# A change to a kernel

A Trainium2 kernel in raw Bass. Each change is traced through the code before it is run; then its result is given, and at the end why.

## The inputs

From the reference program:

~~~python
kernel_name = 'mk_adj_resnorm_d2_adj_r2_2f964a'
~~~

The reference program's inputs, by name, type and shape:

~~~text
x: float32 [4096, 128]
adj: float32 [4096, 4096]
L0_gnn_gat_W: float32 [3, 128, 128]
L0_gnn_gat_a: float32 [3, 256, 1]
L0_gnn_edge_Wih: float32 [384, 128]
L0_gnn_edge_Whh: float32 [384, 128]
L0_gnn_edge_bih: float32 [384]
L0_gnn_edge_bhh: float32 [384]
L0_gnn_node_Wih: float32 [384, 128]
L0_gnn_node_Whh: float32 [384, 128]
L0_gnn_node_bih: float32 [384]
L0_gnn_node_bhh: float32 [384]
L1_gnn_W_proj: float32 [128, 128]
L1_gnn_b_proj: float32 [128]
L1_gnn_W_gcn: float32 [128, 128]
L1_gnn_b_gcn: float32 [128]
~~~

## The kernel

This version passes the check below. Parts that the changes do not touch are left out, as marked.

~~~python
import math
from contextlib import ExitStack
import concourse.bass as bass
from concourse import mybir
ALU = mybir.AluOpType
ACT = mybir.ActivationFunctionType
AX_X = mybir.AxisListType.X
F32 = mybir.dt.float32
F32R = mybir.dt.float32r
BF16 = mybir.dt.bfloat16
I32 = mybir.dt.int32
P = 128
N = 4096
H = 128
HEADS = 3
NB = N // P
CHUNK = 4
CW = CHUNK * P
NCHUNK = NB // CHUNK
GRP = 8
NGRP = NB // GRP
QUARTER = N // 4
PIECE = 4
PW = PIECE * CW
NPIECE = NB // PIECE
NPIECES = NCHUNK * NPIECE
RING = 5
ALPHA = 0.2
NEG_INF = -9000000000000000.0
TOPK = 350
EPS = 1e-5
NPART = 3
NUV = 2 * HEADS
NST = 1 + NPART * NUV
ROWS = 32
LEVELS = 14
NLEV = HEADS * LEVELS
SPAN = 112.0
TOP = 57.0
SCORE_MAX = 65536.0
TINY = 1e-30
F8 = mybir.dt.float8e4
NE = 1 + HEADS
LOWEST = -3.0e38
KINDS = ("edge", "node")
SCRATCH = {
    "e_signed": (NUV, N),
    "ns_t": (P, N),
    "r_den": (HEADS, N),
    "y_t": (NB, P, HEADS * P),
    "adj_top_t": (NB, P, N),
    "shifts": (NCHUNK, 2 * HEADS * CHUNK, P),
}
class Mem:
    def __init__(self, nc, ctx, tag=""):
        self.nc, self.ctx, self.tag = nc, ctx, tag
    def sb(self, name, shape, dt=F32):
        return self.ctx.enter_context(self.nc.sbuf_tensor(self.tag + name, shape, dt))
    def ps(self, name, shape, dt=F32):
        return self.ctx.enter_context(self.nc.psum_tensor(self.tag + name, shape, dt))
def piece_of(n):
    c, g = divmod(n, NPIECE)
    return c, (g + {0: 1, NCHUNK - 1: NCHUNK - 1}.get(c, 0)) % NPIECE
def load_piece(engine, dram, pieces, loaded, n):
    c, g = piece_of(n)
    engine.dma_start(pieces[:, n % RING, :, :], dram["adj_c"][c, :, g * PIECE:(g + 1) * PIECE, :]).then_inc(loaded[n % RING], 16)
def loads_of(n):
    return 16 * (n // RING + (1 if n % RING else 0))
def wait_piece(engine, loaded, cleared, n):
    c, g = piece_of(n)
    if g == c:
        engine.wait_ge(cleared, CHUNK * (c + 1))
    else:
        engine.wait_ge(loaded[n % RING], loads_of(n))
# ... lines 75 to 80 stand in the diff
    def view(dims, dt=F32):
        nonlocal at
        n = math.prod(dims.values()) // (2 if dt == BF16 else 1)
        words, at = flat[:, 0, at:at + n], at + n
        names = list(dims)
        return (words if dt == F32 else words.bitcast(dt)).rearrange(f"p ({' '.join(names)}) -> p {' '.join(names)}", **dims)
    tables = {n: view({"t": NB, "h": HEADS}) for n in ("lev", "ref", "dist", "value")}
    tables["value_parts"] = view({"s": NPART, "t": NB, "h": HEADS}, BF16)
    tables["one_hot"] = view({"t": NB, "h": HEADS, "l": LEVELS}, BF16)
    tables["table"], tables["base"] = view({"h": HEADS, "l": LEVELS}), view({"h": HEADS})
    tables["minus_e"] = view({"t": NB, "h": NE})
    tables["top_col"], tables["back_col"] = view({"a": 1}), view({"a": 1})
    tables["parts"] = flat[:, RING - 1, 0:NPART * NB * NLEV // 2].bitcast(BF16).rearrange("p (t s h l) -> p t s h l", s=NPART, h=HEADS, l=LEVELS)
    return tables
def last_ns_in(ring):
    c = NCHUNK - 1
    return ring[:, SUMS_SLOT + c // PIECE, c % PIECE, :]
def support_phase(nc, sem, dram, keep):
    w_ready, x_t_ready, const_ready = sem("a_w"), sem("a_x_t"), sem("a_const")
    x_ready = [sem(f"a_x{s}") for s in range(RING)]
    exps, parts_made, small = sem("a_exps"), sem("a_parts"), sem("a_small")
    loaded = [sem(f"a_loaded{s}") for s in range(RING)]
    first_loaded = [sem(f"a_first_loaded{j}") for j in range(PIECE)]
    folded, folded_out, uv_done, uv_out, split = (sem("a_" + n) for n in ("folded", "folded_out", "uv_done", "uv_out", "split"))
    filled, cleared, masked, signed, ns_done, ns_out, pos_done, prod_out = (
        sem("a_" + n) for n in ("filled", "cleared", "masked", "signed", "ns_done", "ns_out", "pos_done", "prod_out"))
    e_sum, e_step, e_made, e_turned, ranged = (sem("a_" + n) for n in ("e_sum", "e_step", "e_made", "e_turned", "ranged"))
    flag_step, totals, topped, top_set, e_kept = (sem("a_" + n) for n in ("flag_step", "totals", "topped", "top_set", "e_kept"))
    uv_t_done, uv_t_out = sem("a_uv_t_done"), sem("a_uv_t_out")
    ns_stored = keep["ns_stored"]
    with ExitStack() as ctx:
        m = Mem(nc, ctx)
        pieces, x_t, last_ns = keep["ring"], keep["flat"][:, ES_AT:ES_AT + N], last_ns_in(keep["ring"])
        w_t = m.sb("w_t", [P, HEADS, H])
        a_sb = m.sb("a_sb", [P, HEADS, 2])
        w6 = m.sb("w6", [P, ROWS])
        uv = m.sb("uv", [P, NB, NUV])
        score, limits = m.sb("score", [P, NE]), m.sb("limits", [NE, 3])
        signs = m.sb("signs", [P, PW], F8)
        below_zero = m.sb("below_zero", [P, NPIECES])
        below = m.sb("below", [P, 1])
        prod_sb = [m.sb(f"prod_sb{b}", [P, CW]) for b in range(2)]
        ns_sb = [m.sb(f"ns_sb{b}", [P, CW]) for b in range(2)]
        e_scl = m.sb("e_scl", [NE, CW])
        e_sb = [m.sb(f"e_sb{b}", [NE, CW]) for b in range(2)]
        tops, lows = m.sb("tops", [NE, NCHUNK]), m.sb("lows", [NE, NCHUNK])
        found, held = m.sb("found", [NE, 3]), m.sb("held", [NE, 3])
        low, all_held = m.sb("low", [NE, 1]), m.sb("all_held", [NE, 1])
        top_diag, wide_ones = m.sb("top_diag", [NE, NE]), m.sb("wide_ones", [NE, P])
        safe = m.sb("safe", [1, 2])
        ns_ps = [m.ps(f"ns_ps{b}", [P, CW]) for b in range(2)]
        pos_ps = [m.ps(f"pos_ps{b}", [P, CW]) for b in range(2)]
        e_ps, e_t_ps, uv_ps, end_ps = (m.ps(n, [P, CW]) for n in ("e_ps", "e_t_ps", "uv_ps", "end_ps"))
        w6_ps = end_ps[:, 0:NUV]
        uv_turned = [t[:, :].rearrange("p (r q j) -> p r q j", q=CHUNK, j=ROWS) for t in (uv_ps, end_ps)]
        x_sb, uv_parts, ident, off_diag, ones, mask = (keep[k] for k in ("x_sb", "uv_parts", "ident", "off_diag", "ones", "mask"))
        e_cols, levels = keep["e_cols"], keep["levels"]
        table, base, top_col, back_col, lev, ref, dist, value, value_parts, one_hot, parts, minus_e = (
            keep["tables"][k] for k in ("table", "base", "top_col", "back_col", "lev", "ref", "dist", "value", "value_parts", "one_hot",
                                        "parts", "minus_e"))
        offsets, index = levels[:, 0:NLEV].rearrange("p (h l) -> p h l", h=HEADS), levels[:, 2 * NLEV:2 * NLEV + LEVELS]
        part = [uv_parts[:, :, 1 + k * NUV:1 + (k + 1) * NUV] for k in range(NPART)]
        block = ctx.enter_context(nc.Block())
        @block.sync
        def _(sp):
            for n in range(NPIECE):
                tiles = slice((n + 1) % NPIECE * PIECE, ((n + 1) % NPIECE + 1) * PIECE)
                if n >= RING:
# ... lines 149 to 155 stand in the diff
                    for j in range(PIECE):
                        sp.dma_start(pieces[:, 0, j, :], dram["adj_c"][0, :, PIECE + j, :]).then_inc(first_loaded[j], 16)
                if n == UV_AFTER:
                    sp.dma_start(x_t, dram["x_t"]).then_inc(x_t_ready, 16)
            for n in range(NPIECE, NPIECES):
                sp.wait_ge(masked, n - RING + 1)
                sp.wait_ge(signed, n - RING + 1)
                sp.wait_ge(ns_done, n - RING + 1)
                load_piece(sp, dram, pieces, loaded, n)
        @block.gpsimd
        def _(pool):
            pool.wait_ge(const_ready, 80)
            for n in range(NPIECES):
                c, g = piece_of(n)
                if g != c:
                    continue
                pool.wait_ge(loaded[n % RING], loads_of(n))
                for r in range(CHUNK):
                    one = pieces[:, n % RING, r, r * P:(r + 1) * P]
                    nc.gpsimd.tensor_tensor(one, one, off_diag[:, :], ALU.mult).then_inc(cleared, 1)
        @block.scalar
        def _(act):
            def count_below(n):
                if n:
                    wait_piece(act, loaded, cleared, n)
                if n:
                    act.wait_ge(signed, n)
                nc.scalar.activation(signs[:, :], pieces[:, n % RING, :, :].rearrange("p k n -> p (k n)"), ACT.Relu, scale=-1.0, saturate=False,
                                     accum_out=below_zero[:, n:n + 1]).then_inc(signed, 1)
            def ns_take_out(c):
                b, out = c % 2, ns_sb[c % 2][:, :] if c < NCHUNK - 1 else last_ns
                act.wait_ge(ns_done, NPIECE * (c + 1))
                if c == NCHUNK - 1:
                    act.wait_ge(masked, NPIECES)
                    act.wait_ge(signed, NPIECES)
                elif c >= 2:
                    act.wait_ge(ns_stored[b], 16 * (c // 2))
                nc.scalar.copy(out, ns_ps[b][:, :]).then_inc(ns_out, 1)
                act.wait_ge(ns_out, c + 1)
                act.dma_start(dram["ns_t"][:, c * CW:(c + 1) * CW], out).then_inc(ns_stored[b], 16)
            def pos_take_out(c):
                act.wait_ge(pos_done, c + 1)
# ... lines 198 to 203 stand in the diff
            act.dma_start(w_t[:, :, :], dram["gat_W_t"].rearrange("h g f -> g h f")).then_inc(w_ready, 16)
            act.dma_start(a_sb[:, :, :], dram["gat_a"]).then_inc(w_ready, 16)
            act.dma_start(ident[:, :], dram["ident"]).then_inc(const_ready, 16)
            act.dma_start(score[:, :], dram["score"]).then_inc(const_ready, 16)
            act.dma_start(limits[:, :], dram["limits"]).then_inc(const_ready, 16)
            act.dma_start(keep["levels"][:, :], dram["levels"]).then_inc(const_ready, 16)
            for n in range(NPIECES):
                count_below(n)
                c, g = divmod(n, NPIECE)
                if c and g == 0:
                    ns_take_out(c - 1)
                if c and g == 2:
                    pos_take_out(c - 1)
            pos_take_out(NCHUNK - 1)
            act.wait_ge(small, 11)
            nc.scalar.activation(value[:, :, :], dist[:, :, :], ACT.Exp, bias=top_col[:, :]).then_inc(exps, 1)
            act.wait_ge(e_kept, 2)
            nc.scalar.mul(minus_e[:, :, :], keep["e_cols"][:, :, :], -1.0).then_inc(exps, 1)
            act.wait_ge(ns_stored[0], 16 * (NCHUNK // 2))
            act.wait_ge(ns_stored[1], 16 * (NCHUNK // 2 - 1))
            ns_take_out(NCHUNK - 1)
        @block.vector
        def _(dve):
            nc.vector.memset(ones[:, :], 1.0).then_inc(filled, 1)
            nc.vector.memset(wide_ones[:, :], 1.0).then_inc(filled, 1)
            nc.vector.memset(uv_parts[:, :, :], 0.0).then_inc(filled, 1)
            nc.vector.memset(w6[:, :], 0.0).then_inc(folded_out, 1)
            dve.wait_ge(filled, 3)
            nc.vector.memset(uv_parts[:, :, 0:1], 1.0).then_inc(filled, 1)
            def make_mask(n):
                c, g = piece_of(n)
                if n:
                    wait_piece(dve, loaded, cleared, n)
                else:
                    for j in range(PIECE):
                        dve.wait_ge(first_loaded[j], 16)
                nc.vector.tensor_scalar(mask[:, c, g * PIECE:(g + 1) * PIECE, :], pieces[:, n % RING, :, :], 0.0, None, ALU.is_gt, saturate=False
                                        ).then_inc(masked, 1)
            def cut(tiles):
                n = tiles.stop - tiles.start
                nc.vector.tensor_tensor(one_hot[:, tiles, :, :], lev[:, tiles, :].unsqueeze(3).broadcast_to([P, n, HEADS, LEVELS]),
                                        index.unsqueeze(1).unsqueeze(1).broadcast_to([P, n, HEADS, LEVELS]), ALU.is_equal
                                        ).then_inc(parts_made, 1)
            def make_e(c):
                e = e_sb[c % 2]
                dve.wait_ge(e_sum, c + 1)
                if c:
                    dve.wait_ge(e_made, c)
                nc.vector.tensor_scalar(e_scl[:, :], e_ps[0:NE, :], ALPHA, None, ALU.mult).then_inc(e_step, 1)
                dve.wait_ge(e_step, c + 1)
                if c >= 2:
                    dve.wait_ge(e_turned, c - 1)
                    dve.wait_ge(ranged, 2 * (c - 1))
                nc.vector.tensor_tensor(e[:, :], e_ps[0:NE, :], e_scl[:, :], ALU.max).then_inc(e_made, 1)
                dve.wait_ge(e_made, c + 1)
                nc.vector.tensor_reduce(tops[:, c:c + 1], e[:, :], AX_X, ALU.max).then_inc(ranged, 1)
                nc.vector.tensor_reduce(lows[:, c:c + 1], e[:, :], AX_X, ALU.min).then_inc(ranged, 1)
            for n in range(MASKS_FIRST):
                make_mask(n)
                if n == UV_AFTER - 2:
                    dve.wait_ge(folded, 1)
                    dve.wait_ge(folded_out, 1)
                    nc.vector.tensor_copy(w6[:, 0:NUV], w6_ps).then_inc(folded_out, 1)
                if n == UV_AFTER:
                    dve.wait_ge(uv_t_done, 1)
                    for b in range(2):
                        nc.vector.tensor_copy(prod_sb[b][:, :], pos_ps[b][:, :]).then_inc(uv_t_out, 1)
            dve.wait_ge(uv_done, 1)
            for b in range(2):
                tiles = uv[:, b * NB // 2:(b + 1) * NB // 2, :].rearrange("p (q r) j -> p r q j", r=CHUNK)
                nc.vector.tensor_copy(tiles, uv_turned[b][:, :, :, 0:NUV]).then_inc(uv_out, 1)
            dve.wait_ge(uv_out, 2)
            dve.wait_ge(filled, 4)
            for k in range(NPART):
                nc.vector.tensor_copy(part[k], uv[:, :, :]).then_inc(split, 1)
                dve.wait_ge(split, 2 * k + 1)
                if k < NPART - 1:
                    nc.vector.tensor_tensor(uv[:, :, :], uv[:, :, :], part[k], ALU.subtract).then_inc(split, 1)
                    dve.wait_ge(split, 2 * k + 2)
            for n in range(MASKS_FIRST, NPIECES):
# ... lines 284 to 311 left out
            top = keep["e_max"][:, 1:NE].unsqueeze(1).broadcast_to([P, NB, HEADS])
            nc.vector.tensor_tensor(table[:, :, :], offsets, keep["e_max"][:, 1:NE].unsqueeze(2).broadcast_to([P, HEADS, LEVELS]), ALU.add
                                    ).then_inc(small, 1)
            nc.vector.tensor_scalar(base[:, :], keep["e_max"][:, 1:NE], TOP - SPAN * (LEVELS + 0.5), None, ALU.add).then_inc(small, 1)
            nc.vector.memset(top_col[:, :], TOP).then_inc(small, 1)
            nc.vector.memset(back_col[:, :], MARGIN - TOP).then_inc(small, 1)
            nc.vector.tensor_tensor(dist[:, :, :], top, e, ALU.subtract).then_inc(small, 1)
            dve.wait_ge(small, 5)
            nc.vector.tensor_scalar(lev[:, :, :], dist[:, :, :], 1.0 / SPAN, -0.5, ALU.mult, ALU.add).then_inc(small, 1)
            dve.wait_ge(small, 6)
            nc.vector.tensor_scalar(lev[:, :, :], lev[:, :, :], ROUND, None, ALU.add).then_inc(small, 1)
            dve.wait_ge(small, 7)
            nc.vector.tensor_scalar(lev[:, :, :], lev[:, :, :], -ROUND, 0.0, ALU.add, ALU.max).then_inc(small, 1)
            dve.wait_ge(small, 8)
            nc.vector.tensor_scalar(ref[:, :, :], lev[:, :, :], -SPAN, TOP - 0.5 * SPAN, ALU.mult, ALU.add).then_inc(small, 1)
            dve.wait_ge(small, 9)
            nc.vector.tensor_tensor(ref[:, :, :], ref[:, :, :], top, ALU.add).then_inc(small, 1)
            dve.wait_ge(small, 10)
            nc.vector.tensor_tensor(dist[:, :, :], e, ref[:, :, :], ALU.subtract).then_inc(small, 1)
            halves = [slice(0, NB // 2), slice(NB // 2, NB)]
            cut(halves[0])
            cut(halves[1])
            dve.wait_ge(exps, 1)
            for s in range(NPART):
                nc.vector.tensor_copy(value_parts[:, s, :, :], value[:, :, :]).then_inc(small, 1)
                dve.wait_ge(small, 12 + 2 * s)
                if s < NPART - 1:
                    nc.vector.tensor_tensor(value[:, :, :], value[:, :, :], value_parts[:, s, :, :], ALU.subtract).then_inc(small, 1)
                    dve.wait_ge(small, 13 + 2 * s)
            dve.wait_ge(parts_made, 2)
            for tiles in halves:
                n = tiles.stop - tiles.start
                for s in range(NPART):
                    nc.vector.tensor_tensor(parts[:, tiles, s, :, :], one_hot[:, tiles, :, :],
                                            value_parts[:, s, tiles, :].unsqueeze(3).broadcast_to([P, n, HEADS, LEVELS]), ALU.mult
                                            ).then_inc(parts_made, 1)
            dve.wait_ge(totals, 1)
            nc.vector.tensor_scalar(safe[:, 0:1], uv_ps[0:1, 0:1], 0.0, None, ALU.is_le).then_inc(flag_step, 1)
            nc.vector.tensor_scalar(safe[:, 1:2], uv_ps[0:1, 1:2], 3.0 * NE, None, ALU.is_ge).then_inc(flag_step, 1)
            dve.wait_ge(flag_step, 9)
            nc.vector.tensor_tensor(keep["flags"][0:1, 0:1], safe[:, 0:1], safe[:, 1:2], ALU.mult)
            nc.vector.tensor_copy(keep["flags"][0:1, 1:2], held[0:1, 1:2])
        @block.tensor
        def _(pe):
            def ns_products(n, first=0, end=PIECE):
                c, g = piece_of(n)
                at = n % NPIECE
                if at == 0 and first == 0 and c >= 2:
                    pe.wait_ge(ns_out, c - 1)
                if n:
                    wait_piece(pe, loaded, cleared, n)
                for j in range(first, end):
                    if n == 0:
                        pe.wait_ge(first_loaded[j], 16)
                    mm = nc.tensor.matmul(ns_ps[c % 2][:, :], x_sb[:, g * PIECE + j, :], pieces[:, n % RING, j, :], start=at == 0 and j == 0,
                                          stop=at == NPIECE - 1 and j == PIECE - 1)
                if end == PIECE:
                    mm.then_inc(ns_done, 1)
            def pos_products(c, first=0, end=NPIECE):
                pe.wait_ge(masked, NPIECE * c + end)
                if c == 0:
                    pe.wait_ge(split, 2 * NPART - 1)
                if c >= 2:
                    pe.wait_ge(prod_out, c - 1)
                for i in range(first * PIECE, end * PIECE):
                    q, k = i % CHUNK, piece_of(NPIECE * c + i // PIECE)[1] * PIECE + i % PIECE
                    mm = nc.tensor.matmul(pos_ps[c % 2][q * ROWS:(q + 1) * ROWS, :], uv_parts[:, k, :], mask[:, c, k, :],
                                          start=i < CHUNK, stop=i >= NB - CHUNK)
                if end == NPIECE:
                    mm.then_inc(pos_done, 1)
            def sum_e(c):
                pe.wait_ge(prod_out, c + 1)
                if c:
                    pe.wait_ge(e_made, c)
                else:
                    pe.wait_ge(const_ready, 80)
                nc.tensor.matmul(e_ps[0:NE, :], score[:, :], prod_sb[c % 2][:, :], start=True, stop=True).then_inc(e_sum, 1)
            def turn_e(c):
                pe.wait_ge(e_made, c + 1)
                for r in range(CHUNK):
# ... lines 392 to 399 stand in the diff
                    for h in range(HEADS):
                        last = nc.tensor.matmul(w6_ps[:, 2 * h:2 * h + 2], w_t[:, h, :], a_sb[:, h, :], start=True, stop=True)
                    last.then_inc(folded, 1)
            pe.wait_ge(folded_out, 2)
            pe.wait_ge(x_t_ready, 16)
            for c in range(NCHUNK):
                q = c % CHUNK
                last = nc.tensor.matmul(pos_ps[c // CHUNK][q * ROWS:(q + 1) * ROWS, :], w6[:, :], x_t[:, c * CW:(c + 1) * CW], start=True, stop=True)
            last.then_inc(uv_t_done, 1)
            for n in range(UV_AFTER + 1, NPIECE + 1):
                ns_products(n)
            pe.wait_ge(uv_t_out, 2)
            pe.wait_ge(const_ready, 80)
            for b in range(2):
                for r in range(CHUNK):
                    last = nc.tensor.transpose((uv_ps, end_ps)[b][:, r * P:(r + 1) * P], prod_sb[b][:, r * P:(r + 1) * P], ident[:, :])
            last.then_inc(uv_done, 1)
            end = NCHUNK - 1
            for c in range(1, NCHUNK):
                for g in range(NPIECE if c < end else LAST_EARLY):
                    if c > 1 or g:
                        ns_products(NPIECE * c + g)
                    if g == (1 if c > 1 else 2):
                        pos_products(c - 1)
                    if g == (3 if c < end else 2):
                        sum_e(c - 1)
                    if g == 6:
                        turn_e(c - 1)
            pos_products(end, 0, NPIECE - 1)
            turn_e(end - 1)
            at = NPIECE * end + LAST_EARLY
            ns_products(at, 0, 1)
            pos_products(end, NPIECE - 1)
            ns_products(at, 1, 2)
            sum_e(end)
            ns_products(at, 2)
            turn_e(end)
            ns_products(at + 1, 0, 1)
            pe.wait_ge(filled, 4)
            pe.wait_ge(top_set, 1)
            nc.tensor.matmul(end_ps[:, NE:2 * NE], wide_ones[:, :], top_diag[:, :], start=True, stop=True).then_inc(topped, 1)
            ns_products(at + 1, 1)
            ns_products(at + 2)
            pe.wait_ge(flag_step, 7)
            nc.tensor.matmul(uv_ps[0:1, 1:2], all_held[:, :], ones[0:NE, :], start=True, stop=True)
            nc.tensor.matmul(uv_ps[0:1, 0:1], below[:, :], ones[:, :], start=True, stop=True).then_inc(totals, 1)
            ns_products(NPIECE * end + LAST_EARLY + 3)
def signed_scores_phase(nc, sem, dram, keep):
    loaded = [sem("m_loaded0"), sem("m_loaded1")]
    cleared, masked, mask_free = sem("m_cleared"), sem("m_masked"), sem("m_mask_free")
    products_out = sem("m_products_out")
    e_sum, e_step, e_out = sem("m_e_sum"), sem("m_e_step"), sem("m_e_out")
    sel_loaded = sem("m_sel_loaded")
    e_stored = [sem("m_e_stored0"), sem("m_e_stored1")]
    with ExitStack() as ctx:
        m = Mem(nc, ctx)
        a_t = [m.sb(f"m_a_t{b}", [P, CHUNK, N]) for b in range(2)]
        pos = [m.sb(f"m_pos{b}", [P, CHUNK, GRP * P], BF16) for b in range(2)]
        neg = [m.sb(f"m_neg{b}", [P, CHUNK, GRP * P], BF16) for b in range(2)]
        prod_sb = [m.sb(f"m_prod_sb{b}", [P, 2, CW]) for b in range(2)]
        e_scl = m.sb("m_e_scl", [NUV, CW])
        e_sb = [m.sb(f"m_e_sb{b}", [NUV, CW]) for b in range(2)]
        pos_ps = [m.ps(f"m_pos_ps{b}", [P, CW]) for b in range(2)]
        neg_ps = [m.ps(f"m_neg_ps{b}", [P, CW]) for b in range(2)]
        e_ps = m.ps("m_e_ps", [P, CW])
        sel = m.sb("sel", [P, 2, NUV])
        uv_parts, off_diag = keep["uv_parts"], keep["off_diag"]
        block = ctx.enter_context(nc.Block())
        @block.sync
        def _(sp):
            def load(b, c):
                for r in range(CHUNK):
                    sp.dma_start(a_t[b][:, r, :],
                                 dram["adj_t"][bass.ds(c * CHUNK + r, 1), :, :].rearrange("a p n -> p (a n)")
                                 ).then_inc(loaded[b], 16)
            sp.wait_ge(keep["ns_stored"][1], 16 * (NCHUNK // 2))
            sp.dma_start(sel[:, :, :], dram["sel"]).then_inc(sel_loaded, 16)
            for b in range(2):
                load(b, b)
            with sp.Fori(0, NCHUNK // 2 - 1) as i:
# ... lines 480 to 491 left out
        def _(dve):
# ... lines 493 to 495 left out
            with dve.Fori(0, NCHUNK // 2) as i:
                for b in range(2):
# ... lines 498 to 505 left out
                    nc.vector.tensor_scalar(e_scl[:, :], e_ps[0:NUV, :], ALPHA, None, ALU.mult).then_inc(e_step, 1)
                    dve.wait_ge(e_step, c + 1)
                    dve.wait_ge(e_stored[b], 16 * (i + 1))
                    nc.vector.tensor_tensor(e_sb[b][:, :], e_ps[0:NUV, :], e_scl[:, :], ALU.max).then_inc(e_out, 1)
        @block.tensor
        def _(pe):
            pe.sem_inc(mask_free, 2)
            pe.wait_ge(sel_loaded, 16)
            with pe.Fori(0, NCHUNK // 2) as i:
                for b in range(2):
                    c = 2 * i + b
                    pe.wait_ge(products_out, 2 * (c + 1))
                    for g in range(NGRP):
                        pe.wait_ge(masked, NGRP * c + g + 1)
                        for j in range(GRP):
                            k = g * GRP + j
                            cols = slice(j * P, (j + 1) * P)
                            first, last = k == 0, k == NB - 1
                            nc.tensor.matmul(pos_ps[b][0:NST, :].rearrange("p (r n) -> p r n", n=P), uv_parts[:, k, 0:NST],
                                             pos[g % 2][:, :, cols], start=first, stop=last)
                            mm = nc.tensor.matmul(neg_ps[b][0:NST, :].rearrange("p (r n) -> p r n", n=P), uv_parts[:, k, 0:NST],
# ... lines 527 to 530 left out
                    nc.tensor.matmul(e_ps[0:NUV, :], sel[:, 0, :], prod_sb[b][:, 0, :], start=True, stop=False)
                    nc.tensor.matmul(e_ps[0:NUV, :], sel[:, 1, :], prod_sb[b][:, 1, :], start=False, stop=True
# ... lines 533 to 560 left out
    before = (b - 1) % parities
    return u + NUNIT - max(v for v in range(NUNIT) if slot_of(v, before) == slot_of(u, b))
def signed_attention_phase(nc, sem, dram, keep):
# ... lines 564 to 575 left out
    with ExitStack() as ctx:
# ... lines 577 to 593 left out
        x_sb, ident, den = keep["x_sb"], keep["ident"], keep["den"]
# ... lines 595 to 624 left out
        def _(act):
# ... lines 626 to 628 left out
            def make_bias(t, b, more=True):
                for k in range(4):
                    piece = slice(k * QUARTER, (k + 1) * QUARTER)
# ... lines 632 to 718 left out
        def _(pe):
# ... lines 720 to 729 left out
            def products(t, b, y, u):
                pe.wait_ge(scaled, NUNIT * t + u + 1 + ahead)
                for j in range(UNIT):
                    k = UNIT * u + j
                    mm = nc.tensor.matmul(y_ps[y][:, 0:HEADS * P], x_sb[:, k, :], s_t[u % S_SLOTS][:, j, :],
# ... lines 735 to 793 left out
def tail_programs(nc, sem, dram, keep, banks, m):
# ... lines 795 to 806 left out
    ring, flat, ident, diag, es, x1 = (keep[k] for k in ("ring", "flat", "ident", "diag", "es", "x_sb"))
# ... lines 808 to 814 left out
    buf = {name: ring[:, BUFFER_SLOTS[i // PIECE], i % PIECE, :] for i, name in enumerate(BUFFERS)}
# ... lines 816 to 829 left out
    def rows(c):
        return slice(c * CHUNK, (c + 1) * CHUNK)
    def part_rows(i):
        c, q, end = END_PARTS[i]
        return slice(c * CHUNK + q, c * CHUNK + end)
# ... lines 835 to 874 left out
    def sync_tail(sp):
        def load_unit(u):
            c, g = divmod(u, NPIECE)
            sp.dma_start(piece(u).rearrange("p (k n) -> p k n", n=CW), dram["adj_c"][c, :, g * PIECE:(g + 1) * PIECE, :]
# ... lines 879 to 995 left out
    def vector_tail(dve):
# ... lines 997 to 1039 left out
        def add_x1(i):
            tiles, (c, q, end) = part_rows(i), END_PARTS[i]
            dve.wait_ge(turned2, i + 1)
            nc.vector.tensor_tensor(x1[:, tiles, :], back_ps[i % 2][:, q * P:end * P].rearrange("p (r f) -> p r f", f=H), x1[:, tiles, :], ALU.add
                                    ).then_inc(y2_done, 1)
            dve.wait_ge(y2_done, i + 1)
            center(i, x1[:, tiles, :], mean2[:, tiles], centered2)
        def finish_y(i):
            tiles = part_rows(i)
            dve.wait_ge(squared2, tiles.stop)
            if i < ROOT_ON_ACT:
                t, v, out, at = newton2[:, tiles], var2[:, tiles], root2[:, tiles], ROOT_STEPS * i
                nc.vector.tensor_scalar(t, square_sums2[:, tiles], 1.0 / H, EPS, ALU.mult, ALU.add).then_inc(rooted2, 1)
                nc.vector.tensor_scalar(v, square_sums2[:, tiles], -0.5 / H, -0.5 * EPS, ALU.mult, ALU.add).then_inc(rooted2, 1)
# ... lines 1054 to 1063 left out
            else:
                nc.vector.tensor_scalar(var2[:, tiles], square_sums2[:, tiles], 1.0 / H, EPS, ALU.mult, ALU.add).then_inc(var_made, 1)
                dve.wait_ge(end_root, 2 * (i - ROOT_ON_ACT) + 1)
                nc.vector.reciprocal(root2[:, tiles], root2[:, tiles]).then_inc(end_root, 1)
                dve.wait_ge(end_root, 2 * (i - ROOT_ON_ACT) + 2)
            nc.vector.tensor_tensor(x1[:, tiles, :], x1[:, tiles, :], root2[:, tiles].unsqueeze(2).broadcast_to([P, tiles.stop - tiles.start, H]),
# ... lines 1070 to 1105 left out
    def tensor_tail(pe, combine, es_out):
# ... lines 1107 to 1146 left out
        def graph(u, i, q=0, end=CHUNK, tiles=range(PIECE)):
# ... lines 1148 to 1156 left out
            for j in tiles:
                k = g * PIECE + j
                mm = nc.tensor.matmul(f_ps[i % len(f_ps)][:, q * P:end * P], g_all[:, k, :], piece(u)[:, j * CW + q * P:j * CW + end * P],
                                      start=k == 0, stop=k == NB - 1)
            if tiles.stop == PIECE:
# ... lines 1162 to 1205 left out
        graph(5, 0, tiles=range(0, 2))
        project(end)
        graph(5, 0, tiles=range(2, PIECE))
# ... lines 1209 to 1227 left out
def middle_phase(nc, sem, dram, keep):
# ... lines 1229 to 1237 left out
    with ExitStack() as ctx:
        m = Mem(nc, ctx)
        mask, e_cols, e_max, ident, levels = (keep[k] for k in ("mask", "e_cols", "e_max", "ident", "levels"))
        x_sb, off_diag, es, ones = (keep[k] for k in ("x_sb", "off_diag", "es", "ones"))
        gat_w = m.sb("t_gat_w", [P, HEADS, H])
        table, base, back_col, parts, minus_e = (keep["tables"][k] for k in ("table", "base", "back_col", "parts", "minus_e"))
        sums_sb = [keep["ring"][0:NPART * NLEV, SUMS_SLOT + c // PIECE, c % PIECE, :] for c in range(NCHUNK)]
# ... lines 1245 to 1274 left out
        def _(sp):
# ... lines 1276 to 1282 left out
            for n in range(NPIECES):
# ... lines 1284 to 1286 left out
                if n >= A_RING:
                    sp.wait_ge(terms, PIECE * (n - A_RING + 1))
                else:
                    sp.wait_ge(sums_done, freed(piece_at(n), PW))
                sp.dma_start(piece(n), dram["adj_c"][c, :, g * PIECE:(g + 1) * PIECE, :]).then_inc(loaded[n % A_RING], 16)
# ... lines 1292 to 1381 left out
        def _(dve):
# ... lines 1383 to 1452 left out
            def make_terms(n):
                c, k = divmod(n, NB)
                g = k // PIECE
# ... lines 1456 to 1461 left out
                a = piece(at)[:, k % PIECE, :].unsqueeze(1).broadcast_to([P, HEADS, CW])
# ... lines 1463 to 1488 left out
        def _(pe):
# ... lines 1490 to 1528 left out
            for c in range(NCHUNK):
# ... lines 1530 to 1534 left out
                for k in range(NB):
                    n = NB * c + k
                    pe.wait_ge(terms, n + 1)
                    for h in range(HEADS):
                        mm = nc.tensor.matmul(y_ps[c % 2][h][:, :], x_sb[:, k, :], term(n)[:, h, :], start=k == 0, stop=k == NB - 1)
# ... lines 1540 to 1551 left out
def combine_phase(nc, sem, dram, keep):
    recip, turned, out, stored, w_ready = (sem("c_" + n) for n in ("recip", "turned", "out", "stored", "w"))
    loaded, supports, scaled, summed = [sem("c_loaded0"), sem("c_loaded1")], sem("c_supports"), sem("c_scaled"), sem("c_summed")
    with ExitStack() as ctx:
# ... lines 1556 to 1578 left out
        def _(dve):
# ... lines 1580 to 1584 left out
            for c in range(NCHUNK):
                b, cols = c % 2, slice(c * CW, (c + 1) * CW)
# ... lines 1587 to 1773 left out
    stage(0, 0, 0, before=False, after=True, long_before=False)
    stage(1, 1, 0, before=True, after=True, long_before=False)
# ... lines 1776 to 1779 left out
def norm_phase(nc, sem, dram, keep):
# ... lines 1781 to 1783 left out
    with ExitStack() as ctx:
# ... lines 1785 to 1802 left out
        def _(dve):
            dve.wait_ge(keep["squared"], NB + 1)
            inverse_roots(nc, dve, var[:, :], root[:, :], keep["square_sums"][:, :], var_made, rooted)
            def finish_x(c):
                rows = slice(c * CHUNK, (c + 1) * CHUNK)
# ... lines 1808 to 1873 left out
def graph_phase(nc, sem, dram, keep, source):
# ... lines 1875 to 1882 left out
    with ExitStack() as ctx:
# ... lines 1884 to 1896 left out
        def _(sp):
# ... lines 1898 to 1906 left out
            for c in range(NCHUNK):
                rows = slice(c * CHUNK, (c + 1) * CHUNK)
# ... lines 1909 to 1917 left out
        def _(dve):
# ... lines 1919 to 1935 left out
            def finish(part, first, end):
                tiles = slice(first * CHUNK, end * CHUNK)
                dve.wait_ge(squared, end * CHUNK + 1)
                inverse_roots(nc, dve, var[:, tiles], root[:, tiles], square_sums[:, tiles], var_made, rooted, part)
                for c in range(first, end):
                    rows = slice(c * CHUNK, (c + 1) * CHUNK)
# ... lines 1942 to 1955 left out
        def _(act):
# ... lines 1957 to 1970 left out
            def take_root(part, first, end):
                tiles = slice(first * CHUNK, end * CHUNK)
                act.wait_ge(var_made, part + 1)
                nc.scalar.activation(root[:, tiles], var[:, tiles], ACT.Sqrt).then_inc(rooted, 1)
# ... lines 1975 to 2085 left out
def build(nc, dram):
    with ExitStack() as top:
# ... lines 2088 to 2109 left out
        keep["x_sb"] = keep["y_all"] = m.sb("x_sb", [P, NB, H])
        keep["uv_parts"] = m.sb("uv_parts", [P, NB, ROWS], BF16)
        with ExitStack() as ahead:
# ... lines 2113 to 2115 left out
            keep["ring"] = Mem(nc, ring).sb("pieces", [P, RING, PIECE, CW])
# ... lines 2117 to 2145 left out
def host_constants():
    import numpy as np
    ident = np.eye(P, dtype=np.float32)
    sel = np.zeros((P, 2, NUV), np.float32)
# ... lines 2150 to 2154 left out
    score = np.zeros((CHUNK, ROWS, NE), np.float32)
# ... lines 2156 to 2165 left out
def host_layout(inputs):
    import numpy as np
    adj, x = np.asarray(inputs["adj"]), np.asarray(inputs["x"])
    lay = {
        "x_t": x.T,
        "x_p": x.reshape(NB, P, H).transpose(1, 0, 2),
# ... lines 2172 to 2190 left out
    arrays, dram = {}, {}
    for name, a in {**host_layout(inputs), **host_constants()}.items():
        arrays["in_" + name] = a
        dram[name] = nc.dram_tensor("in_" + name, a.shape, mybir.dt.from_np(a.dtype), kind="ExternalInput").ap()
    for name, shape in SCRATCH.items():
        dram[name] = nc.dram_tensor("scratch_" + name, shape, F32, kind="Internal").ap()
# ... lines 2197 to 2199 left out
~~~

## The check

Each version is built for the chip and then run in the instruction-level simulator with its race detector on. The run must end, and the outputs must be finite and agree with the reference within bounds. A version can fail by a data race, a semaphore race, a deadlock, NaN or inf, wrong values, a read of memory that it has not written, or a refusal by the build. The simulator fills memory that was never written with NaN and refuses most reads of bytes that still belong to an earlier tile.

## Change 1, to the kernel above

~~~diff
--- before.py
+++ after.py
@@ -75,6 +75,7 @@
 UV_AFTER = NPIECE - 1
 MASKS_FIRST = UV_AFTER + 2
 LAST_EARLY = 4
+WARM = 8
 def tables_in(ring):
     flat = ring[:, :, :, :].rearrange("p s k n -> p s (k n)")
     at = 0
@@ -149,7 +150,8 @@
                     sp.wait_ge(masked, n - RING + 1)
                     sp.wait_ge(signed, n - RING + 1)
                     sp.wait_ge(ns_done, n - RING + 1)
-                sp.dma_start(x_sb[:, tiles, :], dram["x_p"][:, tiles, :]).then_inc(x_ready[n % RING], 16)
+                if n:
+                    sp.dma_start(x_sb[:, tiles, :], dram["x_p"][:, tiles, :]).then_inc(x_ready[n % RING], 16)
                 if n:
                     load_piece(sp, dram, pieces, loaded, n)
                 else:
@@ -198,6 +200,8 @@
                 if c >= 2:
                     act.wait_ge(e_sum, c - 1)
                 nc.scalar.copy(prod_sb[c % 2][:, :], pos_ps[c % 2][:, :]).then_inc(prod_out, 1)
+            for tiles in (slice(PIECE, PIECE + 1), slice(PIECE + 1, 2 * PIECE)):
+                act.dma_start(x_sb[:, tiles, :], dram["x_p"][:, tiles, :]).then_inc(x_ready[0], 16)
             for j in range(PIECE):
                 act.wait_ge(first_loaded[j], 16)
             act.dma_start(off_diag[:, :], dram["off_diag"]).then_inc(const_ready, 16)
@@ -392,8 +396,12 @@
                     at = (c * CHUNK + r) * NE
                     mm = nc.tensor.transpose(e_t_ps[:, at:at + NE], e_sb[c % 2][:, r * P:(r + 1) * P], ident[0:NE, 0:NE])
                 mm.then_inc(e_turned, 1)
+            pe.wait_ge(filled, 4)
+            zeros = uv_parts[:, :, :].rearrange("p k j -> p (k j)")
+            for n in range(WARM):
+                nc.tensor.matmul(e_ps[:, :], zeros[:, CW:CW + P], zeros[:, 0:CW], start=True, stop=True)
             for n in range(UV_AFTER + 1):
-                pe.wait_ge(x_ready[n % RING], 16 * (n // RING + 1))
+                pe.wait_ge(x_ready[n % RING], 16 * (n // RING + 1 + (n % RING == 0)))
                 ns_products(n)
                 if n == UV_AFTER - 3:
                     pe.wait_ge(w_ready, 32)
~~~

### Trace

1. Hunks in order.
 - `WARM = 8`: a constant.
 - sync: the `x_p` load for n = 0 becomes conditional on `if n:`; buffer `x_sb` tiles 4..7, semaphore `x_ready[0]`.
 - scalar: two DMAs at the head of its queue write `x_sb[:, 4:5]` and `x_sb[:, 5:8]`, each adding 16 to `x_ready[0]`.
 - tensor: a wait `filled >= 4`, then eight matmuls from `uv_parts` (BF16) into `e_ps`; the wait on `x_ready` gains `(n % RING == 0)`.

2. Which tiles did n = 0 load? `tiles = slice((n + 1) % NPIECE * PIECE, ...)` gives 4..8 for n = 0. The new slices are `slice(4, 5)` and `slice(5, 8)`: the same four tiles. Both source and destination are `[P, tiles, H]`. Coverage is unchanged.

3. Counts on `x_ready`. RING = 5, NPIECE = 32/4 = 8, UV_AFTER = 7. Loads for n = 0..7 go to slots 0,1,2,3,4,0,1,2. Slot 0 receives 16 + 16 from scalar and 16 from n = 5, total 48. Waits: n = 0 gives 16·(0+1+1) = 32; n = 5 gives 16·(1+1+1) = 48; n = 1 gives 16; n = 6 gives 32 on slot 1; n = 7 gives 32 on slot 2. All reachable, all the full sum at that point.

4. Can the wait for 32 on slot 0 be met by different increments? The n = 5 load also increments `x_ready[0]`. On sync it sits behind `if n >= RING:` with `sp.wait_ge(ns_done, n - RING + 1)`, so `ns_done >= 1`. `ns_done` reaches 1 at the last matmul of `ns_products(0)`, which follows the tensor wait for 32. So n = 5's increment comes only after 32 is reached and observed. The two scalar DMAs are both in flight on one semaphore, but the only wait is for their complete sum of 32, so no partial count is mistaken for one load. That closes the semaphore question.

5. Writers and readers of `x_sb` tiles 4..7. The first reader is `ns_products(0)`: `piece_of(0)` is c = 0, g = 1, tiles 4..7, after the wait for 32. Is anything still using `x_sb` earlier? The support phase is the first user on the printed lines, and sync used to write the same region without a wait. The scalar DMA has no earlier dependency in this phase.

6. Scalar order: the new DMAs are issued before `act.wait_ge(first_loaded[j], 16)`. They wait for nothing, and sync's `first_loaded` loads do not depend on scalar. No cycle there.

7. Warm matmuls' operands. `uv_parts` is `[P, NB, ROWS]` = 32·32 = 1024 BF16 columns. `zeros[:, CW:CW + P]` is 512..640, stationary 128 columns; `zeros[:, 0:CW]` is 512 moving columns. Output `e_ps[:, :]` is `[128, 512]` F32, one 2 KiB bank. Both operands BF16, K = 128. Merging (k j) over a full contiguous view is legal. The shapes are legal.

8. Are those bytes written? `nc.vector.memset(uv_parts[:, :, :], 0.0)` is the third `filled` increment; `dve.wait_ge(filled, 3)` precedes the column memset to 1.0, the fourth. The tensor wait of 4 covers both. Values are 0 and 1, finite.

9. Who overwrites `uv_parts` while the warm matmuls read? `nc.vector.tensor_copy(part[k], uv...)` comes after `uv_out >= 2`, after `dve.wait_ge(uv_done, 1)`. `uv_done` is incremented by the last transpose, issued after the warm matmuls, and the Trainium skill's TensorE page says matmuls complete in program order. So that write is ordered behind the reads.

10. Who else touches `e_ps`? `sum_e(0)` writes rows 0..NE with `start=True`, on the same engine later. Its first_mm clears the bits of quadrant 0 and overwrites; `make_e` reads only `e_ps[0:NE, :]`, after `e_sum`. Rows 32..127 of the warm result go unread. No other engine reads `e_ps` before `e_sum >= 1`. Eight `start=True, stop=True` groups, each complete, leave no open group. `e_ps` is its own full-bank tensor, so `ns_ps`, `pos_ps` and `end_ps` share no bank with it.

11. Could the new tensor wait deadlock? `filled >= 4` needs only Vector memsets at its head, with `dve.wait_ge(filled, 3)` met by its own three. Vector's make_mask follows later. A later `pe.wait_ge(filled, 4)` stays satisfied. `filled` is never raised past 4 on the printed lines.

12. Does the tail of the phase see `x_ready` again? No printed line after this loop waits on it; a second phase has its own semaphores. The removed sync DMA carried no wait that others relied on.

13. Weighing. The riskiest access is the shared `x_ready[0]` with three DMAs; `sp.wait_ge(ns_done, n - RING + 1)` closes it. The eight matmuls into `e_ps` are ordered by tensor order and `e_sum`. No fault was found, and the forecast is a pass.

Verdict before the run: it passes the check (chance of passing: 93 in 100).

### Result

The version passed the check.

## Why change 1 passed

A near version failed with a data race:

~~~text
RaceCondition: Single-core race (core 0)
READ(uv_parts) without proper synchronization with prior op WRITE(uv_parts) which is DVE instruction #5, but this READ is only synchronized with DVE instructions through #3.
Prior Instruction I-626 : DVE Memset wait:S[a_filled]>=3 out=[dt.bfloat16@uv_parts_set:[[1024, 128], [32, 32]]] mode=Const constant=16256  update:S[a_filled]++1
Current Instruction I-921 :  PE Matmult wait:S[a_filled]>=3 out=[dt.float32@e_ps_set:[[512, 128], [1, 512]]] in=[dt.bfloat16@uv_parts_set:[[1024, 128], [1, 512]], dt.bfloat16@uv_parts_set+512:[[1024, 128], [1, 128]]] start_tensor_calc=True stop_tensor_calc=True tile_size=(128, 128) tile_position=(0, 0) 
~~~

From that version to this one:

~~~diff
--- before.py
+++ after.py
@@ -397,5 +397,5 @@
                     mm = nc.tensor.transpose(e_t_ps[:, at:at + NE], e_sb[c % 2][:, r * P:(r + 1) * P], ident[0:NE, 0:NE])
                 mm.then_inc(e_turned, 1)
-            pe.wait_ge(filled, 3)
+            pe.wait_ge(filled, 4)
             zeros = uv_parts[:, :, :].rearrange("p k j -> p (k j)")
             for n in range(WARM):
~~~

The easiest place to break is the new early read of `uv_parts`. The warm matmuls read `zeros[:, 0:CW]` and `zeros[:, CW:CW + P]`, which together cover columns 0 to 639. Vector initialises that range in two writes, the second over only some of its columns. The third `filled` increment follows `memset(uv_parts[:, :, :], 0.0)`. Then, after `dve.wait_ge(filled, 3)`, `memset(uv_parts[:, :, 0:1], 1.0)` writes one column in each group of 32, and makes the count 4.

`pe.wait_ge(filled, 4)` places the matmuls behind both writes. The near version waited for 3, the same value that releases the second memset, so read and write were unordered. The message names that pair: DVE instruction #5, with output step 32 over `uv_parts_set`, against the PE Matmult, synchronized only through #3. The rule comes from the code and the message: where only the writers' semaphore orders a read behind them, the read must wait for the count reached by the last writer of its bytes.

Later writes by `tensor_copy(part[k], ...)` stand behind `uv_done`, which the tensor queue raises after the warm matmuls. The split `x_p` load is closed by 16·(0+1+1) = 32 on `x_ready[0]`; the n = 5 load cannot contribute to it, since it waits for `ns_done` of at least 1.

On a chip. No chip run of this version is shown, and a pass in the simulator leaves that open.

The trace in hindsight. Step 8 decided it: the count of 4 covers both the zero memset and the column memset. Steps 3 and 4 recount correctly: slot 0 gets 48 in all, with waits at 32 and 48. Step 9 orders the later overwrite through `uv_done`. Step 13 ranks the shared `x_ready[0]` as the riskiest access, while the near version failed at the `filled` wait, already closed in step 8. Step 5 rests the absence of an earlier `x_sb` user on the printed lines, and step 12 does so for later waits on `x_ready`; the pass reports no race there in the simulator.

To carry over. When an added early read takes a buffer that is initialised in two writes, check that its wait reaches the count of the last write over those bytes, not the count that merely releases that write.
